# A change to a kernel

A Trainium2 kernel in Tile. Each change is traced through the code before it is run; then its result is given, and at the end why.

## The inputs

The reference program's inputs, by name, type and shape:

~~~text
x: float32 [128, 64, 128]
ctx_1024: float32 [128, 64, 128]
mask_BxSxS2_bf1: bool [128, 64, 64]
g_xattn: float32 [4]
g_ffn: float32 [4]
L0_xattn_Wq: float32 [128, 1024]
L0_xattn_Wk: float32 [128, 1024]
L0_xattn_Wv: float32 [128, 1024]
L0_xattn_Wo: float32 [1024, 128]
L0_ffn_W_sw: float32 [128, 8]
L0_ffn_b_sw: float32 [8]
L0_ffn_W1: float32 [8, 128, 512]
L0_ffn_b1: float32 [8, 512]
L0_ffn_W2: float32 [8, 512, 128]
L0_ffn_b2: float32 [8, 128]
L1_xattn_wq: float32 [128, 128]
L1_xattn_bq: float32 [128]
L1_xattn_wk: float32 [128, 128]
L1_xattn_bk: float32 [128]
L1_xattn_wv: float32 [128, 128]
L1_xattn_bv: float32 [128]
L1_xattn_wo: float32 [128, 128]
L1_xattn_bo: float32 [128]
L1_ffn_w1: float32 [512, 128]
L1_ffn_b1: float32 [512]
L1_ffn_w2: float32 [128, 512]
L1_ffn_b2: float32 [128]
L2_xattn_Wq: float32 [128, 128]
L2_xattn_bq: float32 [128]
L2_xattn_Wk: float32 [128, 128]
L2_xattn_bk: float32 [128]
L2_xattn_Wv: float32 [128, 128]
L2_xattn_bv: float32 [128]
L2_xattn_Wo: float32 [128, 128]
L2_xattn_bo: float32 [128]
L2_ffn_router_kernel_DE: float32 [128, 8]
L2_ffn_kernel_gating_EDF: float32 [8, 128, 256]
L2_ffn_kernel_up_EDF: float32 [8, 128, 256]
L2_ffn_kernel_down_EFD: float32 [8, 256, 128]
L3_xattn_Wq: float32 [128, 128]
L3_xattn_bq: float32 [128]
L3_xattn_Wk: float32 [128, 128]
L3_xattn_bk: float32 [128]
L3_xattn_Wv: float32 [128, 128]
L3_xattn_bv: float32 [128]
L3_xattn_Wo: float32 [128, 128]
L3_xattn_bo: float32 [128]
L3_ffn_Wg: float32 [128, 8]
L3_ffn_W1: float32 [8, 128, 512]
L3_ffn_b1: float32 [8, 512]
L3_ffn_W2: float32 [8, 512, 128]
L3_ffn_b2: float32 [8, 128]
~~~

## The kernel

This version passes the check below. Parts that the changes do not touch are left out, as marked.

~~~python
import math
from contextlib import ExitStack
import concourse.bass as bass
import concourse.tile as tile
from concourse import mybir
from concourse._compat import with_exitstack
from concourse.masks import make_identity
F32 = mybir.dt.float32
I32 = mybir.dt.int32
U8 = mybir.dt.uint8
AF = mybir.ActivationFunctionType
ALU = mybir.AluOpType
AX = mybir.AxisListType
WAIT = mybir.DependencyInfo(mybir.DependencyClass.Sync, mybir.DependencyReason.DATA)
PSUM = bass.MemoryType.PSUM
DRAM = bass.MemoryType.DRAM
P = 128
D = 128
S = 64
H = 16
E = 8
FF = 512
FF2 = 256
NJ = 34
LN_EPS = 1e-5
RMS_EPS = 1e-5
MAGIC = 12582912.0
ERF_SCALE = math.sqrt(2.0) / 1.41421
class Net:
    def __init__(self, ctx, tc, io, out):
        self.ctx, self.tc, self.nc, self.io, self.out = ctx, tc, tc.nc, io, out
        self.NT = io["x"].shape[0] // P
        self.T = self.NT * P
        self.CAP = self.T // E
        assert self.T % E == 0 and self.CAP % P == 0 and self.NT % 4 == 0
    def setup(self):
        nc, tc, io = self.nc, self.tc, self.io
        NT, T = self.NT, self.T
        self.const = const = self.ctx.enter_context(tc.tile_pool(name="const", bufs=1))
        self.keep = keep = self.ctx.enter_context(tc.tile_pool(name="keep", bufs=1))
        self.stat = self.ctx.enter_context(tc.tile_pool(name="stat", bufs=2))
        self.wts = self.ctx.enter_context(tc.tile_pool(name="wts", bufs=1))
        self.dram = self.ctx.enter_context(tc.tile_pool(name="dram", bufs=2, space=DRAM))
        self.x = keep.tile([P, NT, D], F32, name="x_sb")
        self.ctxT = keep.tile([P, T], F32, name="ctxT_sb")
# ... lines 46 to 55 left out
        gx = const.tile([P, 8], F32, name="gx")
        nc.sync.dma_start(gx[:, 0:4], io["g_xattn"].partition_broadcast(P))
        nc.sync.dma_start(gx[:, 4:8], io["g_ffn"].partition_broadcast(P))
        self.tg = const.tile([P, 8], F32, name="tg")
        nc.scalar.activation(self.tg, gx, AF.Tanh)
        self.ident = const.tile([P, P], F32, name="ident")
        make_identity(nc, self.ident)
        self.ones = const.tile([P, P], F32, name="ones")
        nc.gpsimd.memset(self.ones, 1.0)
        self.tri = const.tile([P, P], F32, name="tri")
        nc.gpsimd.affine_select(
            out=self.tri, in_=self.ones, compare_op=ALU.is_ge, fill=0.0,
            base=0, pattern=[[1, P]], channel_multiplier=-1,
        )
        self.sel = const.tile([P, S], F32, name="sel")
        nc.vector.tensor_add(self.sel, self.ident[:, 0:S], self.ident[:, S : 2 * S])
        hm = const.tile([P, H], F32, name="hm")
        nc.gpsimd.affine_select(
            out=hm, in_=self.ones[:, :H], compare_op=ALU.is_ge, fill=0.0,
            base=0, pattern=[[-8, H]], channel_multiplier=1,
        )
        nc.gpsimd.affine_select(
            out=hm, in_=hm, compare_op=ALU.is_ge, fill=0.0,
            base=7, pattern=[[8, H]], channel_multiplier=-1,
        )
        self.m8 = const.tile([P, 8], F32, name="m8")
        nc.vector.tensor_reduce(self.m8, hm.rearrange("p (c t) -> p c t", t=2), AX.X, ALU.add)
        m2 = const.tile([P, 2], F32, name="m2")
        nc.vector.tensor_reduce(m2, hm.rearrange("p (c t) -> p t c", t=2), AX.X, ALU.add)
        self.m2s = const.tile([P, 2], F32, name="m2s")
        nc.vector.tensor_scalar_mul(self.m2s, m2, 1.0 / math.sqrt(8.0))
        io8 = const.tile([P, E], I32, name="io8")
        nc.gpsimd.iota(io8, pattern=[[1, E]], base=0, channel_multiplier=0)
        iof = const.tile([P, E], F32, name="iof")
        nc.vector.tensor_copy(iof, io8)
        self.first = const.tile([P, E], F32, name="first")
        nc.vector.tensor_scalar(self.first, iof, -1.0, float(E), ALU.mult, ALU.add)
        self.base = const.tile([P, E], F32, name="base")
        nc.vector.tensor_scalar(self.base, iof, float(self.CAP), -1.0, ALU.mult, ALU.add)
        sp = const.tile([P, NT], I32, name="sp")
        nc.gpsimd.iota(sp, pattern=[[P, NT]], base=E * self.CAP, channel_multiplier=1)
        self.spare = const.tile([P, NT], F32, name="spare")
        nc.vector.tensor_copy(self.spare, sp)
        self.zero = const.tile([P, D], F32, name="zero")
        nc.gpsimd.memset(self.zero, 0.0)
        self.new_stats()
        for i in range(NT):
            self.tile_stats(i)
    def load(self, name, shape, view=None, tag=None):
        t = self.wts.tile(list(shape), F32, tag=tag or name, name=name)
        src = self.io[name] if view is None else view
        self.nc.sync.dma_start(t, src)
        return t
    def load_row(self, name, n):
        t = self.wts.tile([1, n], F32, tag=name, name=name + "_row")
        self.nc.sync.dma_start(t, self.io[name].unsqueeze(0))
        return t
    def load_everywhere(self, name, shape, tag=None):
        t = self.wts.tile([P, *shape], F32, tag=tag or name, name=name + "_all")
        self.nc.sync.dma_start(t, self.io[name].partition_broadcast(P))
        return t
    def slots_for(self, layer):
        self.rows_dram = self.dram.tile(
            [E * self.CAP + self.T, D], F32, tag="slots", name=f"slots{layer}"
        )
        self.cleared = []
    def clear_slots(self, i):
        rows = (E * self.CAP + self.T) // self.NT
        n = rows // P
        clear = self.nc.sync.dma_start(
            self.rows_dram[i * rows : (i + 1) * rows, :].rearrange("(n p) d -> p n d", p=P),
            self.zero.unsqueeze(1).to_broadcast([P, n, D]),
        )
        self.cleared.append(clear.ins.name)
    def new_stats(self):
        self.mv = self.stat.tile([P, self.NT, 2], F32, tag="mv", name="mv")
    def tile_stats(self, i):
        nc = self.nc
        st = self.stat.tile([P, 6], F32, tag="bn", name="bn", bufs=4)
        nc.vector.bn_stats(st, self.x[:, i, :])
        nc.vector.bn_aggr(self.mv[:, i, :], st)
    def rsqrt(self, r, v, pool, n):
        nc = self.nc
        a = pool.tile([P, n], F32, tag="rs_a", name="rs_a")
        b = pool.tile([P, n], F32, tag="rs_b", name="rs_b")
        nc.scalar.activation(a, v, AF.Sqrt)
        nc.vector.reciprocal(b, a)
        nc.vector.tensor_mul(a, b, b)
        nc.vector.tensor_mul(a, a, v)
        nc.vector.tensor_scalar(a, a, -0.5, 1.5, ALU.mult, ALU.add)
        nc.vector.tensor_mul(r, a, b)
    def begin(self):
        nc = self.nc
        v = self.stat.tile([P, self.NT], F32, tag="ve", name="ve")
        nc.vector.tensor_scalar_add(v, self.mv[:, :, 1], LN_EPS)
        self.rstd = self.stat.tile([P, self.NT], F32, tag="rstd", name="rstd")
        self.rsqrt(self.rstd, v, self.stat, self.NT)
        self.mean = self.mv
        self.new_stats()
    def norm(self, dst, i):
        self.nc.vector.tensor_scalar(
            dst, self.x[:, i, :], self.mean[:, i, 0:1], self.rstd[:, i : i + 1],
            ALU.subtract, ALU.mult,
        )
    def norm_T(self, work, psum, i0, n, dst=None, keep=None):
        nc = self.nc
        pt = psum.tile([P, n, P], F32, tag="pj", name="pxn")
        for k in range(n):
            if keep is None:
                xn = work.tile([P, D], F32, tag="xn", name="xn")
            else:
                xn = keep[:, i0 + k, :]
            self.norm(xn, i0 + k)
            nc.tensor.transpose(pt[:, k, :], xn, self.ident)
        if dst is None:
            dst = work.tile([P, n * P], F32, tag="xnT", name="xnT")
        nc.scalar.copy(dst, pt.rearrange("p n t -> p (n t)"))
        return dst
    def residual(self, i, ps, gate, stats=True):
        self.nc.vector.scalar_tensor_tensor(
            self.x[:, i, :], ps, gate, self.x[:, i, :], ALU.mult, ALU.add
        )
        if stats:
            self.tile_stats(i)
    def wide_weights(self):
        nc, io = self.nc, self.io
        self.w0_stack = ExitStack()
        pool = self.w0_stack.enter_context(self.tc.tile_pool(name="wa_w", bufs=1))
        self.w0 = {}
        for n, q in (("Wq", nc.sync), ("Wk", nc.scalar), ("Wv", nc.sync)):
            self.w0[n] = pool.tile([P, H * 64], F32, tag=n, name="L0_" + n)
            q.dma_start(self.w0[n], io["L0_xattn_" + n])
        self.w0["Wo"] = pool.tile([P, 8, D], F32, tag="Wo", name="L0_Wo")
        nc.scalar.dma_start(self.w0["Wo"], io["L0_xattn_Wo"].rearrange("(c p) e -> p c e", p=P))
    def wide_attention(self, gate):
        nc, tc = self.nc, self.tc
        self.begin()
        self.slots_for(0)
        w = self.w0
        with ExitStack() as st:
            fix = st.enter_context(tc.tile_pool(name="wa_fix", bufs=1))
            work = st.enter_context(tc.tile_pool(name="wa", bufs=2))
            ps_pj = st.enter_context(tc.tile_pool(name="wa_pj", bufs=2, space=PSUM))
            ps_sc = st.enter_context(tc.tile_pool(name="wa_sc", bufs=2, space=PSUM))
            ps_tp = st.enter_context(tc.tile_pool(name="wa_tp", bufs=2, space=PSUM))
            ps_av = st.enter_context(tc.tile_pool(name="wa_av", bufs=2, space=PSUM))
            qblk = []
            for k in range(2):
                t = fix.tile([P, 8, 2, P], F32, tag=f"qblk{k}", name=f"qblk{k}")
                nc.gpsimd.memset(t, 0.0)
                qblk.append(t)
            pools = (work, ps_pj, ps_sc, ps_tp, ps_av)
            kv = self.wide_project(0, w, qblk[0], *pools)
            for i in range(self.NT):
                self.clear_slots(i)
                a = self.wide_scores(qblk[i % 2], kv[0], *pools)
                v = kv[1]
                if i + 1 < self.NT:
                    kv = self.wide_project(i + 1, w, qblk[(i + 1) % 2], *pools)
                self.wide_values(i, gate, w, a, v, *pools)
        self.w0_stack.close()
    def wide_project(self, i, w, qb, work, ps_pj, ps_sc, ps_tp, ps_av):
        nc = self.nc
        xnT = self.norm_T(work, ps_pj, i, 1)
        tok = self.ctxT[:, i * P : (i + 1) * P]
        kT = work.tile([P, 8, P], F32, tag="kT", name="kT")
        v = work.tile([P, H * 64], F32, tag="v", name="v")
        for hf in range(2):
            cs = slice(4 * hf, 4 * hf + 4)
            pq = ps_pj.tile([P, 4, 2, S], F32, tag="pj", name="pq")
# ... lines 226 to 232 left out
            pk = ps_pj.tile([P, 4, P], F32, tag="pj", name="pk")
# ... lines 234 to 239 left out
            pv = ps_pj.tile([P, 512], F32, tag="pj", name="pv")
# ... lines 241 to 245 left out
    def wide_scores(self, qb, kT, work, ps_pj, ps_sc, ps_tp, ps_av):
        nc = self.nc
        halves = []
        for hf in range(2):
            sc = ps_sc.tile([P, 8, S], F32, tag="sc", name="sc")
# ... lines 251 to 259 left out
    def wide_values(self, i, gate, w, halves, v, work, ps_pj, ps_sc, ps_tp, ps_av):
        nc = self.nc
        aT = work.tile([P, 8, P], F32, tag="aT", name="aT")
        for hf in range(2):
            pt = ps_tp.tile([P, 4, P], F32, tag="tp", name="pt")
# ... lines 265 to 268 left out
        oT = work.tile([P, 8, P], F32, tag="oT", name="oT")
        for b in range(2):
            rows = slice(b * S, (b + 1) * S)
            po = ps_av.tile([P, 8, S], F32, tag="av", name="po")
# ... lines 273 to 281 left out
        py = ps_pj.tile([P, D], F32, tag="pj", name="py")
# ... lines 283 to 287 left out
    def softmax(self, work, sc, sums):
        nc = self.nc
        n = 8
        mx = work.tile([P, n], F32, tag="mx", name="mx", bufs=4)
        nc.vector.reduce_max(mx, sc, axis=AX.X)
        a = work.tile([P, n, S], F32, tag="a", name="a", bufs=4)
# ... lines 294 to 298 left out
        sm = work.tile([P, n], F32, tag="sm", name="sm", bufs=4)
        nc.vector.reduce_sum(sm, a, axis=AX.X)
# ... lines 301 to 303 left out
    def narrow_weights(self, layer):
        nc, io = self.nc, self.io
        up = layer != 1
        name = lambda n: f"L{layer}_xattn_{(n[0].upper() if up and n[0] == 'w' else n[0]) + n[1:]}"
        w = {}
        for n in ("wq", "wk", "wv"):
            w[n] = self.load(name(n), [P, D], tag=f"n_{n}")
        for n in ("bq", "bk"):
            w[n] = self.load(name(n), [P, 1], tag=f"n_{n}")
        w["bv"] = self.load_everywhere(name("bv"), [D], tag="n_bv")
        w["bo"] = self.wts.tile([1, D], F32, tag="n_bo", name=name("bo") + "_row")
        nc.sync.dma_start(w["bo"], io[name("bo")].unsqueeze(0))
        if layer == 2:
            w["wo"] = self.wts.tile([P, 2, D], F32, tag="n_wo2", name="wo2")
            view = io[name("wo")].rearrange("(a q) e -> q a e", q=S)
            for h in range(2):
                nc.sync.dma_start(w["wo"][h * S : (h + 1) * S], view)
        else:
            w["wo"] = self.load(name("wo"), [P, D], tag="n_wo")
        return w
    def narrow_attention(self, layer, gate, w):
        nc, tc = self.nc, self.tc
        self.begin()
        with ExitStack() as st:
            fix = st.enter_context(tc.tile_pool(name=f"na{layer}_fix", bufs=1))
            self.work = st.enter_context(tc.tile_pool(name=f"na{layer}", bufs=2))
            self.ps_pj = st.enter_context(tc.tile_pool(name=f"na{layer}_pj", bufs=2, space=PSUM))
            self.ps_sc = st.enter_context(tc.tile_pool(name=f"na{layer}_sc", bufs=2, space=PSUM))
            self.ps_tp = st.enter_context(tc.tile_pool(name=f"na{layer}_tp", bufs=2, space=PSUM))
            self.ps_av = st.enter_context(tc.tile_pool(name=f"na{layer}_av", bufs=1, space=PSUM))
            self.ps_o = st.enter_context(tc.tile_pool(name=f"na{layer}_o", bufs=1, space=PSUM))
            vblk, o = [], []
            for k in range(2):
                t = fix.tile([P, 2, 4, NJ], F32, tag=f"vblk{k}", name=f"vblk{k}")
                nc.gpsimd.memset(t, 0.0)
                nc.gpsimd.memset(t[0:S, :, :, 32:33], 1.0)
                nc.gpsimd.memset(t[S:P, :, :, 33:34], 1.0)
                vblk.append(t)
                t = fix.tile([P, 2, D], F32, tag=f"o{k}", name=f"o{k}")
                nc.gpsimd.memset(t, 0.0)
                o.append(t)
            neg = None
            if layer == 2:
                neg = fix.tile([P, 1], F32, tag="neg", name="neg")
                nc.gpsimd.memset(neg, -1e9)
            last = None
            if layer == 3:
                self.slots_for(3)
            for i in range(self.NT):
                if layer == 3:
                    self.clear_slots(i)
                if i % 4 == 0:
                    qm, kT, off = self.narrow_project(i, layer, w)
                units = self.narrow_scores(i, layer, w, qm, kT, off, vblk[i % 2], neg)
                if last is not None:
                    self.narrow_values(layer, w, gate, *last)
                last = (i, units, vblk[i % 2], o[i % 2])
            self.narrow_values(layer, w, gate, *last)
    def narrow_project(self, i, layer, w):
        nc, work = self.nc, self.work
        nb = 8
        xnT = self.norm_T(work, self.ps_pj, i, 4)
        pq = self.ps_pj.tile([P, nb, S], F32, tag="pj", name="pq")
        nc.tensor.matmul(pq, lhsT=w["wq"], rhs=xnT, start=True, stop=True)
        qm = work.tile([P, nb, 2, S], F32, tag="qm", name="qm")
# ... lines 369 to 372 left out
        pk = self.ps_pj.tile([P, 4 * P], F32, tag="pj", name="pk")
# ... lines 374 to 376 left out
        kT = work.tile([P, nb, S], F32, tag="kT", name="kT")
        nc.scalar.activation(kT.rearrange("p b k -> p (b k)"), pk, AF.Identity, bias=w["bk"])
        off = None
        if layer == 2:
            on = work.tile([P, nb, S], U8, tag="on", name="on")
# ... lines 382 to 384 left out
            off = work.tile([P, nb, S], U8, tag="off", name="off")
            nc.vector.tensor_single_scalar(off, on, 0.0, op=ALU.is_equal)
        return qm, kT, off
    def narrow_scores(self, i, layer, w, qm, kT, off, vb, neg):
        nc, work = self.nc, self.work
        b0 = 2 * (i % 4)
        kx = work.tile([P, 2, 8, S], F32, tag="kx", name="kx")
# ... lines 392 to 397 left out
        pv = self.ps_pj.tile([P, 2, 4, 2, 16], F32, tag="pj", name="pv")
# ... lines 399 to 404 left out
        bv = w["bv"].rearrange("p (j c e) -> p j c e", j=4, c=2)
# ... lines 406 to 414 left out
        for b in range(2):
            sc = self.ps_sc.tile([P, 8, S], F32, tag="sc", name="sc")
# ... lines 417 to 428 left out
    def stable(self, sc):
        nc, work = self.nc, self.work
        den = work.tile([P, 8, S], F32, tag="den", name="den")
        nc.vector.tensor_scalar(den, sc, 0.0, -1.0, ALU.min, ALU.add)
        nc.vector.reciprocal(den, den)
        a = work.tile([P, 8, S], F32, tag="a", name="a", bufs=4)
        nc.vector.scalar_tensor_tensor(a, sc, 0.0, den, ALU.max, ALU.subtract)
        return a
    def narrow_values(self, layer, w, gate, i, units, vb, o):
        nc, work = self.nc, self.work
        pav = self.ps_av.tile([P, 2, 4, NJ], F32, tag="av", name="pav")
        for b in range(2):
            af = units[b].rearrange("p c k -> p (c k)")
            pt = self.ps_tp.tile([P, 4, P], F32, tag="tp", name="pt")
            for j in range(4):
                nc.tensor.transpose(pt[:, j, :], af[:, j * P : (j + 1) * P], self.ident)
            aT = work.tile([P, 4, P], F32, tag="aT", name="aT")
# ... lines 446 to 450 left out
        pv = pav.rearrange("p b j n -> p (b j) n")
        r = work.tile([P, 8, 2], F32, tag="r", name="r")
        nc.vector.reciprocal(r, pv[:, :, 32:34])
        ov = o.rearrange("p b (j c h d) -> p (b j) c h d", j=4, c=2, h=2)
        for h in range(2):
            rows = slice(h * S, (h + 1) * S)
            nc.vector.tensor_tensor(
                ov[rows, :, :, h, :],
                pv[rows, :, 0:32].rearrange("p m (c h d) -> p m c h d", c=2, h=2)[:, :, :, h, :],
                r[rows].unsqueeze(3).to_broadcast([S, 8, 2, 8]),
                ALU.mult,
            )
        py = self.ps_o.tile([P, D], F32, tag="y", name="py")
        if layer == 2:
            oc = o.rearrange("p b (s a) -> p b a s", a=2)
            for b in range(2):
                rows = slice(b * S, (b + 1) * S)
                for a in range(2):
                    nc.tensor.matmul(
                        py[rows, :], lhsT=oc[:, b, a, :], rhs=w["wo"][:, a, :],
                        start=(a == 0), stop=False,
                    )
                nc.tensor.matmul(
                    py[rows, :], lhsT=self.ones[0:1, 0:S], rhs=w["bo"], start=False, stop=True
                )
        else:
            po = self.ps_o.tile([P, P], F32, tag="y", name="po")
            for b in range(2):
                nc.tensor.matmul(
                    po[:, b * S : (b + 1) * S], lhsT=o[:, b, :], rhs=self.sel, start=True, stop=True
                )
            oT = work.tile([P, P], F32, tag="oT", name="oT")
            nc.scalar.copy(oT, po)
            nc.tensor.matmul(py, lhsT=oT, rhs=w["wo"], start=True, stop=False)
            nc.tensor.matmul(py, lhsT=self.ones[0:1, :], rhs=w["bo"], start=False, stop=True)
        self.residual(i, py, gate)
    def router_logits(self, work, psum, wname, keep=None, keepT=None, bias=None):
        nc = self.nc
        wr = self.load(wname, [P, E], tag="router")
        lg = work.tile([P, self.NT, E], F32, tag="lg", name="lg", bufs=1)
        for i in range(0, self.NT, 4):
            dst = None if keepT is None else keepT[:, i * P : (i + 4) * P]
            xnT = self.norm_T(work, psum, i, 4, dst=dst, keep=keep)
            pl = psum.tile([P, 4, E], F32, tag="pl", name="pl")
            for k in range(4):
                nc.tensor.matmul(
                    pl[:, k, :], lhsT=xnT[:, k * P : (k + 1) * P], rhs=wr, start=True, stop=True
                )
            if bias is None:
                nc.vector.tensor_copy(lg[:, i : i + 4, :], pl)
            else:
                nc.vector.tensor_add(
                    lg[:, i : i + 4, :], pl, bias.unsqueeze(1).to_broadcast([P, 4, E])
                )
        return lg
    def each(self, t):
        return t.unsqueeze(2).to_broadcast([P, self.NT, E])
    def over(self, t):
        return t.unsqueeze(1).to_broadcast([P, self.NT, E])
    def small(self, work, name, experts=True, dtype=F32):
        shape = [P, self.NT, E] if experts else [P, self.NT]
        return work.tile(shape, dtype, tag=name, name=name, bufs=1)
    def probabilities(self, work, lg):
        nc = self.nc
        m = self.small(work, "p_m", experts=False)
        nc.vector.reduce_max(m, lg, axis=AX.X)
        nc.vector.tensor_tensor(lg, lg, self.each(m), ALU.subtract)
        nc.scalar.activation(lg, lg, AF.Exp)
        nc.vector.reduce_sum(m, lg, axis=AX.X)
        nc.vector.reciprocal(m, m)
        nc.vector.tensor_tensor(lg, lg, self.each(m), ALU.mult)
    def argmax(self, work, p, tag):
        nc = self.nc
        m = self.small(work, "am_m" + tag, experts=False)
        oh = self.small(work, "am_oh" + tag)
        k = self.small(work, "am_k", experts=False)
        nc.vector.reduce_max(m, p, axis=AX.X)
        nc.vector.tensor_tensor(oh, p, self.each(m), ALU.is_equal)
        nc.vector.tensor_tensor(oh, oh, self.over(self.first), ALU.mult)
        nc.vector.reduce_max(k, oh, axis=AX.X)
        nc.vector.tensor_tensor(oh, oh, self.each(k), ALU.is_equal)
        return m, oh
    def places(self, work, psum, oh, rows):
        nc, NT = self.nc, self.NT
# ... lines 535 to 537 left out
        ps = psum.tile([P, NT, E], F32, tag="pj", name="upto")
        nc.tensor.matmul(flat(ps), lhsT=self.tri, rhs=flat(oh), start=True, stop=True)
        pa = psum.tile([P, NT, E], F32, tag="pl", name="total")
        nc.tensor.matmul(flat(pa), lhsT=self.ones, rhs=flat(oh), start=True, stop=True)
        tot = work.tile([P, E, NT], F32, tag="pl_t", name="tot", bufs=1)
        nc.vector.tensor_copy(tot, pa.rearrange("p n e -> p e n"))
        one = work.tile([P, E, NT], F32, tag="pl_1", name="one", bufs=1)
        nc.gpsimd.memset(one, 1.0)
        acc = work.tile([P, E, NT], F32, tag="pl_a", name="acc", bufs=1)
        enf = lambda t: t.rearrange("p e n -> p (e n)")
        nc.vector.tensor_tensor_scan(enf(acc), enf(one), enf(tot), 0.0, ALU.mult, ALU.add)
        before = work.tile([P, E], F32, tag="pl_b", name="before", bufs=1)
# ... lines 550 to 560 left out
        nc.vector.reduce_sum(cnt, t, axis=AX.X)
# ... lines 562 to 566 left out
        nc.vector.reduce_sum(row, t, axis=AX.X)
# ... lines 568 to 572 left out
    def slot_weights(self, layer):
        w = {}
        io = self.io
        w["w1"] = self.wts.tile([P, E, FF], F32, tag="f_w1", name=f"L{layer}_w1")
        w["w2"] = self.wts.tile([P, E, 4, D], F32, tag="f_w2", name=f"L{layer}_w2")
        for e in range(E):
            self.nc.sync.dma_start(w["w1"][:, e], io[f"L{layer}_ffn_W1"][e])
            self.nc.sync.dma_start(
                w["w2"][:, e], io[f"L{layer}_ffn_W2"][e].rearrange("(c p) d -> p c d", p=P)
            )
        w["b1"] = self.load(f"L{layer}_ffn_b1", [P, E * 4], tag="f_b1")
        w["b2"] = self.load_everywhere(f"L{layer}_ffn_b2", [E, D], tag="f_b2")
        return w
    def slot_experts(self, layer, gate, w):
        nc, tc, NT = self.nc, self.tc, self.NT
        slots = self.rows_dram
        self.begin()
        with ExitStack() as st:
            psum = st.enter_context(tc.tile_pool(name=f"se{layer}_ps", bufs=2, space=PSUM))
            hold = st.enter_context(tc.tile_pool(name=f"se{layer}_h", bufs=1))
            xn = hold.tile([P, NT, D], F32, tag="xn_all", name="xn_all")
            rows, g = self.route(layer, gate, hold, psum, xn)
            puts = []
            for i in range(NT):
                put = nc.gpsimd.indirect_dma_start(
                    out=slots, out_offset=bass.IndirectOffsetOnAxis(ap=rows[:, i : i + 1], axis=0),
                    in_=xn[:, i, :], in_offset=None,
                )
                tc.declare_no_dep(put.ins, group=f"put{layer}", reason="rows apart")
                tc.add_to_no_dep_group(f"put{layer}", put.ins)
                puts.append(put.ins.name)
                for clear in self.cleared:
                    tc.add_manual_dep(put.ins, clear, WAIT, reason="slots are clear")
            work = st.enter_context(tc.tile_pool(name=f"se{layer}", bufs=2))
            if layer == 0:
                b1 = work.tile([P, E * 4], F32, tag="b1s", name="b1s", bufs=1)
                nc.vector.tensor_scalar_mul(b1, w["b1"], ERF_SCALE)
            for e in range(E):
                self.expert(layer, e, w, w["b1"] if layer == 3 else b1, work, psum, puts)
            for i in range(NT):
                y = work.tile([P, D], F32, tag="y", name="y", bufs=4)
                nc.gpsimd.indirect_dma_start(
                    out=y, out_offset=None, in_=slots,
                    in_offset=bass.IndirectOffsetOnAxis(ap=rows[:, i : i + 1], axis=0),
                )
                self.residual(i, y, gate if layer == 0 else g[:, i : i + 1], stats=layer == 0)
    def route(self, layer, gate, hold, psum, xn):
        nc = self.nc
        with self.tc.tile_pool(name=f"rt{layer}", bufs=2) as work:
# ... lines 622 to 639 left out
    def expert(self, layer, e, w, b1, work, psum, puts):
        nc, CAP = self.nc, self.CAP
        n = CAP // P
        view = self.rows_dram[e * CAP : (e + 1) * CAP, :].rearrange("(n p) d -> p n d", p=P)
        xe = work.tile([P, n, D], F32, tag="xe", name="xe")
        get = nc.sync.dma_start(xe, view)
        for put in puts:
            self.tc.add_manual_dep(get.ins, put, WAIT, reason="all tokens are in their slots")
        ye = work.tile([P, n, D], F32, tag="ye", name="ye")
        for t0 in range(0, n, 4):
            nt = min(4, n - t0)
            pt = psum.tile([P, nt, P], F32, tag="pj", name="pxe")
            for t in range(nt):
                nc.tensor.transpose(pt[:, t, :], xe[:, t0 + t, :], self.ident)
            xT = work.tile([P, nt * P], F32, tag="xeT", name="xeT")
            nc.vector.tensor_copy(xT, pt.rearrange("p n t -> p (n t)"))
            hT = work.tile([P, 4, nt * P], F32, tag="hT", name="hT")
            for c in range(4):
                ph = psum.tile([P, nt * P], F32, tag="ph", name="ph")
# ... lines 659 to 666 left out
            py = psum.tile([P, nt, D], F32, tag="pl", name="pye")
# ... lines 668 to 679 left out
    def ternary(self, w, work, psum):
# ... lines 681 to 683 left out
        sm = work.tile([P, 1], F32, tag="tq_s", name="tq_s", bufs=1)
        nc.vector.tensor_reduce(sm, flat, AX.X, ALU.add, apply_absolute_value=True)
        pm = psum.tile([P, 1], F32, tag="pj", name="tq_p")
        nc.tensor.matmul(pm, lhsT=self.ones, rhs=sm, start=True, stop=True)
        sc = work.tile([P, 1], F32, tag="tq_c", name="tq_c", bufs=1)
        inv = work.tile([P, 1], F32, tag="tq_i", name="tq_i", bufs=1)
# ... lines 690 to 696 left out
    def quant_scales(self, work, ss, am, n, width):
        nc = self.nc
        r = work.tile([P, n], F32, tag="q_r", name="q_r")
        nc.vector.tensor_scalar(ss, ss, 1.0 / width, RMS_EPS, ALU.mult, ALU.add)
        self.rsqrt(r, ss, work, n)
        up = work.tile([P, n], F32, tag="q_up", name="q_up")
# ... lines 703 to 707 left out
        down = work.tile([P, n], F32, tag="q_dn", name="q_dn")
        nc.vector.reciprocal(down, am)
        return up, down
    def quantise(self, v, up, down):
        nc = self.nc
        nc.vector.tensor_scalar(v, v, up, MAGIC, ALU.mult, ALU.add)
        nc.vector.tensor_scalar(v, v, -MAGIC, 127.0, ALU.add, ALU.min)
        nc.vector.tensor_scalar(v, v, -128.0, down, ALU.max, ALU.mult)
    def bit_weights(self):
        w1 = self.load("L1_ffn_w1", [P, FF])
        view = self.io["L1_ffn_w2"].rearrange("(c p) d -> p c d", p=P)
        w2 = self.load("L1_ffn_w2", [P, 4, D], view)
        return w1, w2, self.load_row("L1_ffn_b1", FF), self.load_row("L1_ffn_b2", D)
    def bit_ffn(self, gate, w):
        nc, tc, NT = self.nc, self.tc, self.NT
        G = min(16, NT)
        self.begin()
        with ExitStack() as st:
            work = st.enter_context(tc.tile_pool(name="bf", bufs=2))
            psum = st.enter_context(tc.tile_pool(name="bf_ps", bufs=2, space=PSUM))
            w1, w2, b1, b2 = w
            w1 = self.ternary(w1, work, psum)
            w2 = self.ternary(w2, work, psum)
            for i0 in range(0, NT, G):
                xn = work.tile([P, G, D], F32, tag="xn_g", name="xn_g")
                ss = work.tile([P, G], F32, tag="ss", name="ss")
                am = work.tile([P, G], F32, tag="am", name="am")
                for k in range(G):
                    self.norm(xn[:, k, :], i0 + k)
                    sq = work.tile([P, D], F32, tag="sq", name="sq")
                    nc.scalar.activation(sq, xn[:, k, :], AF.Square, accum_out=ss[:, k : k + 1])
                nc.vector.tensor_reduce(am, xn, AX.X, ALU.max, apply_absolute_value=True)
                up, down = self.quant_scales(work, ss, am, G, D)
                h = work.tile([P, G, FF], F32, tag="h", name="h", bufs=1)
                ss = work.tile([P, G], F32, tag="ss2", name="ss2")
                am = work.tile([P, G], F32, tag="am2", name="am2")
                for k in range(G):
                    self.quantise(xn[:, k, :], up[:, k : k + 1], down[:, k : k + 1])
                    pt = psum.tile([P, P], F32, tag="pt1", name="pxq")
                    nc.tensor.transpose(pt, xn[:, k, :], self.ident)
                    xT = work.tile([P, P], F32, tag="xqT", name="xqT")
                    nc.vector.tensor_copy(xT, pt)
                    ph = psum.tile([P, FF], F32, tag="ph", name="ph")
                    nc.tensor.matmul(ph, lhsT=self.ones[0:1, :], rhs=b1, start=True, stop=False)
                    nc.tensor.matmul(ph, lhsT=xT, rhs=w1, start=False, stop=True)
                    nc.scalar.activation(h[:, k, :], ph, AF.Gelu)
                    sq = work.tile([P, FF], F32, tag="sq2", name="sq2")
                    nc.scalar.activation(sq, h[:, k, :], AF.Square, accum_out=ss[:, k : k + 1])
                    nc.vector.tensor_reduce(
                        am[:, k : k + 1], h[:, k, :], AX.X, ALU.max, apply_absolute_value=True
                    )
                up, down = self.quant_scales(work, ss, am, G, FF)
                for k in range(G):
                    self.quantise(h[:, k, :], up[:, k : k + 1], down[:, k : k + 1])
                    pt = psum.tile([P, 4, P], F32, tag="pt4", name="phq")
                    for c in range(4):
                        nc.tensor.transpose(pt[:, c, :], h[:, k, c * P : (c + 1) * P], self.ident)
                    hT = work.tile([P, 4, P], F32, tag="hqT", name="hqT")
                    nc.scalar.copy(hT, pt)
                    py = psum.tile([P, D], F32, tag="pj", name="py")
                    nc.tensor.matmul(py, lhsT=self.ones[0:1, :], rhs=b2, start=True, stop=False)
                    for c in range(4):
                        nc.tensor.matmul(
                            py, lhsT=hT[:, c, :], rhs=w2[:, c, :], start=False, stop=(c == 3)
                        )
                    self.residual(i0 + k, py, gate)
    def dense_weights(self):
        io, w = self.io, {}
        gu = self.wts.tile([P, 2, E, FF2], F32, tag="f_w1", name="L2_gu")
        dn = self.wts.tile([P, E, 2, D], F32, tag="f_w2", name="L2_down")
        for e in range(E):
            self.nc.sync.dma_start(gu[:, 0, e], io["L2_ffn_kernel_gating_EDF"][e])
            self.nc.sync.dma_start(gu[:, 1, e], io["L2_ffn_kernel_up_EDF"][e])
            self.nc.sync.dma_start(
                dn[:, e], io["L2_ffn_kernel_down_EFD"][e].rearrange("(c p) d -> p c d", p=P)
            )
        return gu, dn
    def dense_experts(self, gate, w):
        nc, tc, NT = self.nc, self.tc, self.NT
        gu, dn = w
        self.begin()
        with ExitStack() as st:
            work = st.enter_context(tc.tile_pool(name="de", bufs=2))
            psum = st.enter_context(tc.tile_pool(name="de_ps", bufs=1, space=PSUM))
            xT = work.tile([P, self.T], F32, tag="xnT_all", name="xnT_all", bufs=1)
            p = self.router_logits(work, psum, "L2_ffn_router_kernel_DE", keepT=xT)
            self.probabilities(work, p)
            m1, oh1 = self.argmax(work, p, "1")
            q = self.small(work, "p2")
            nc.vector.scalar_tensor_tensor(q, oh1, -2.0, p, ALU.mult, ALU.add)
            m2, oh2 = self.argmax(work, q, "2")
            w1 = self.small(work, "w1", experts=False)
            w2 = self.small(work, "w2", experts=False)
            nc.vector.tensor_sub(w2, m2, m1)
            nc.scalar.activation(w2, w2, AF.Exp)
            nc.vector.tensor_scalar_add(w1, w2, 1.0)
            nc.vector.reciprocal(w1, w1)
            nc.vector.tensor_scalar(w1, w1, gate, None, ALU.mult)
            nc.vector.tensor_mul(w2, w2, w1)
            nc.vector.tensor_tensor(oh1, oh1, self.each(w1), ALU.mult)
            nc.vector.tensor_tensor(oh2, oh2, self.each(w2), ALU.mult)
            fw = self.small(work, "fw")
            nc.vector.tensor_add(fw, oh1, oh2)
            for i0 in range(0, NT, 4):
                xb = xT[:, i0 * P : (i0 + 4) * P]
                for e in range(E):
                    f = work.tile([P, 2, 4 * P], F32, tag="f", name="f")
                    for c in range(2):
                        cols = slice(c * P, (c + 1) * P)
                        pg = psum.tile([P, 4 * P], F32, tag="pg", name="pg", bufs=2)
                        nc.tensor.matmul(pg, lhsT=gu[:, 0, e, cols], rhs=xb, start=True, stop=True)
                        pu = psum.tile([P, 4 * P], F32, tag="pu", name="pu", bufs=2)
                        nc.tensor.matmul(pu, lhsT=gu[:, 1, e, cols], rhs=xb, start=True, stop=True)
                        s = work.tile([P, 4 * P], F32, tag="s", name="s", bufs=3)
                        nc.scalar.activation(s, pg, AF.Silu)
                        nc.vector.tensor_mul(f[:, c, :], s, pu)
                    pd = psum.tile([P, 4, D], F32, tag="pd", name="pd", bufs=2)
                    for t in range(4):
                        for c in range(2):
                            nc.tensor.matmul(
                                pd[:, t, :], lhsT=f[:, c, t * P : (t + 1) * P], rhs=dn[:, e, c, :],
                                start=(c == 0), stop=(c == 1),
                            )
                    for t in range(4):
                        self.residual(
                            i0 + t, pd[:, t, :], fw[:, i0 + t, e : e + 1], stats=(e == E - 1)
                        )
@with_exitstack
def flamingo_kernel(ctx: ExitStack, tc: tile.TileContext, io: dict, out: bass.AP):
    net = Net(ctx, tc, io, out)
    net.setup()
    xg = lambda layer: net.tg[:, layer : layer + 1]
    fg = lambda layer: net.tg[:, 4 + layer : 5 + layer]
    w_ffn = net.slot_weights(0)
    net.wide_attention(xg(0))
    w_att = net.narrow_weights(1)
    net.slot_experts(0, fg(0), w_ffn)
    w_ffn = net.bit_weights()
    net.narrow_attention(1, xg(1), w_att)
    w_att = net.narrow_weights(2)
    net.bit_ffn(fg(1), w_ffn)
    w_ffn = net.dense_weights()
    net.narrow_attention(2, xg(2), w_att)
    w_att = net.narrow_weights(3)
    net.dense_experts(fg(2), w_ffn)
    w_ffn = net.slot_weights(3)
    net.narrow_attention(3, xg(3), w_att)
    net.slot_experts(3, fg(3), w_ffn)
    ov = out.rearrange("(n p) d -> p n d", p=P)
    for i in range(0, net.NT, 4):
        tc.nc.sync.dma_start(ov[:, i : i + 4, :], net.x[:, i : i + 4, :])
def _layouts(inputs):
    import numpy as np
    a = {k: np.asarray(v) for k, v in inputs.items()}
    d = {k: v for k, v in a.items() if k not in ("x", "ctx_1024", "mask_BxSxS2_bf1")}
    d["x"] = a["x"].reshape(-1, D)
    d["ctxT"] = a["ctx_1024"].reshape(-1, D).T
    d["mask"] = a["mask_BxSxS2_bf1"].view(np.uint8)
    for n in ("wq", "wk", "wv", "wo"):
        d["L1_xattn_" + n] = a["L1_xattn_" + n].T
    for n in ("Wq", "Wk", "Wv", "Wo"):
# ... lines 869 to 873 left out
    for n in ("L0_ffn_b1", "L3_ffn_b1"):
        d[n] = a[n].reshape(E * FF // P, P).T
    return {k: np.ascontiguousarray(v) for k, v in d.items()}
def kernel(**inputs):
    import concourse.bacc as _bacc
    from concourse.bass_utils import run_bass_kernel_spmd as _run
    shape = tuple(inputs["x"].shape)
    d = _layouts(inputs)
    nc = _bacc.Bacc("TRN2", target_bir_lowering=False, num_devices=1)
    arrays, io = {}, {}
    for name, v in d.items():
        arrays[f"in_{name}_dram"] = v
        io[name] = nc.dram_tensor(
            f"in_{name}_dram", v.shape, mybir.dt.from_np(v.dtype), kind="ExternalInput"
        ).ap()
    out = nc.dram_tensor("out_0_dram", (shape[0] * shape[1], D), F32, kind="ExternalOutput").ap()
# ... lines 890 to 894 left out
~~~

## The check

Each version is built for the chip and then run in the instruction-level simulator with its race detector on. The run must end, and the outputs must be finite and agree with the reference within bounds. A version can fail by a data race, a semaphore race, a deadlock, NaN or inf, wrong values, a read of memory that it has not written, or a refusal by the build. The simulator fills memory that was never written with NaN and refuses most reads of bytes that still belong to an earlier tile. Tile gives a tile its slot at its first write; tiles of one tag take their slots in the order in which the code first writes them, while other ready work may be reordered; a deadlock over slots is found when the kernel is built.

## Change 1, to the kernel above

~~~diff
--- before.py
+++ after.py
@@ -7,6 +7,7 @@
 from concourse.masks import make_identity
 F32 = mybir.dt.float32
 I32 = mybir.dt.int32
+BF16 = mybir.dt.bfloat16
 U8 = mybir.dt.uint8
 AF = mybir.ActivationFunctionType
 ALU = mybir.AluOpType
@@ -84,6 +85,27 @@
         nc.vector.tensor_reduce(m2, hm.rearrange("p (c t) -> p t c", t=2), AX.X, ALU.add)
         self.m2s = const.tile([P, 2], F32, name="m2s")
         nc.vector.tensor_scalar_mul(self.m2s, m2, 1.0 / math.sqrt(8.0))
+        self.mc = const.tile([P, 2], F32, name="mc")
+        nc.vector.tensor_reduce(
+            self.mc, hm.rearrange("p (j c t) -> p c j t", c=2, t=2), AX.XY, ALU.add
+        )
+        self.dn = const.tile([P, 4, 2, S], F32, name="dn")
+        nc.gpsimd.memset(self.dn, -1.0)
+        for j in range(4):
+            rows = slice(32 * j, 32 * j + 32)
+            nc.gpsimd.affine_select(
+                out=self.dn[rows], in_=self.dn[rows], compare_op=ALU.is_equal, fill=0.0,
+                base=0, pattern=[[-2, 4], [-1, 2], [0, S]], channel_multiplier=1,
+            )
+        self.one3 = const.tile([P, P], BF16, name="one3")
+        nc.gpsimd.memset(self.one3, 0.0)
+        for r in (0, 32, 64):
+            nc.gpsimd.memset(self.one3[r : r + 1, :], 1.0)
+        self.mpad = []
+        for k in range(2):
+            t = const.tile([P, 4, 32], F32, name=f"mpad{k}")
+            nc.gpsimd.memset(t, 0.0)
+            self.mpad.append(t)
         io8 = const.tile([P, E], I32, name="io8")
         nc.gpsimd.iota(io8, pattern=[[1, E]], base=0, channel_multiplier=0)
         iof = const.tile([P, E], F32, name="iof")
@@ -484,6 +506,220 @@
             nc.tensor.matmul(py, lhsT=oT, rhs=w["wo"], start=True, stop=False)
             nc.tensor.matmul(py, lhsT=self.ones[0:1, :], rhs=w["bo"], start=False, stop=True)
         self.residual(i, py, gate)
+    def head_weights(self, layer):
+        nc, io = self.nc, self.io
+        up = layer != 1
+        name = lambda n: f"L{layer}_xattn_{(n[0].upper() if up and n[0] == 'w' else n[0]) + n[1:]}"
+        w = {}
+        for n in ("wq", "wk", "wv"):
+            w[n] = self.load(name(n), [P, D], tag=f"n_{n}")
+        for n in ("bq", "bk"):
+            w[n] = self.load(name(n), [P, 1], tag=f"n_{n}")
+        w["wo"] = self.wts.tile([P, D], F32, tag="n_wo", name="n_wo")
+        view = io[name("wo")].rearrange("(m t e) n -> t m e n", t=2, e=8)
+        for t in range(2):
+            nc.sync.dma_start(w["wo"][t * S : (t + 1) * S, :], view[t])
+        w["bv"] = self.load_everywhere(name("bv"), [D], tag="n_bv")
+        w["bo"] = self.load_everywhere(name("bo"), [D], tag="n_bo_all")
+        return w
+    def head_attention(self, layer, gate, w):
+        nc, tc = self.nc, self.tc
+        self.begin()
+        with ExitStack() as st:
+            fix = st.enter_context(tc.tile_pool(name=f"ha{layer}_fix", bufs=1))
+            self.work = st.enter_context(tc.tile_pool(name=f"ha{layer}", bufs=2))
+            self.ps_pj = st.enter_context(tc.tile_pool(name=f"ha{layer}_pj", bufs=2, space=PSUM))
+            self.ps_sc = st.enter_context(tc.tile_pool(name=f"ha{layer}_sc", bufs=4, space=PSUM))
+            self.ps_av = st.enter_context(tc.tile_pool(name=f"ha{layer}_av", bufs=2, space=PSUM))
+            self.vb = []
+            for k in range(2):
+                t = fix.tile([P, 32, 2, 32], F32, name=f"vb{k}")
+                nc.gpsimd.memset(t, 0.0)
+                nc.gpsimd.memset(t[0:S, :, :, 16:24], 1.0)
+                nc.gpsimd.memset(t[S:P, :, :, 24:32], 1.0)
+                self.vb.append(t)
+            w["bqm"] = fix.tile([P, 2], F32, name="bqm")
+            nc.vector.tensor_scalar(w["bqm"], self.m2s, w["bq"], None, ALU.mult)
+            w["bkm"] = fix.tile([P, 2], F32, name="bkm")
+            nc.vector.tensor_scalar(w["bkm"], self.mc, w["bk"], None, ALU.mult)
+            w["bvr"] = fix.tile([P, 2, 16, 2, 8], F32, name="bvr")
+            bv = w["bv"].rearrange("p (j c t e) -> p c j t e", j=4, c=2, t=2)
+            for n in range(4):
+                for c in range(2):
+                    nc.vector.tensor_copy(w["bvr"][:, c, 4 * n : 4 * n + 4], bv[:, c])
+            wog = fix.tile([P, D], F32, name="wog")
+            nc.vector.tensor_scalar(wog, w["wo"], gate, None, ALU.mult)
+            w["wog"] = wog
+            rest = fix.tile([P, D], F32, name="bo_rest")
+            nc.vector.tensor_scalar(rest, w["bo"], gate, None, ALU.mult)
+            w["bo3"] = fix.tile([P, 4, D], BF16, name="bo3")
+            nc.gpsimd.memset(w["bo3"], 0.0)
+            part = fix.tile([P, D], BF16, name="bo_part")
+            for r in (0, 32, 64):
+                nc.vector.tensor_copy(part, rest)
+                nc.vector.tensor_sub(rest, rest, part)
+                nc.vector.tensor_copy(
+                    w["bo3"][r : r + 1], part[r : r + 1].unsqueeze(1).to_broadcast([1, 4, D])
+                )
+            if layer == 3:
+                self.slots_for(3)
+            NH = self.NT // 2
+            late = 2 if layer == 1 else 1
+            proj, mx, aT = {}, {}, {}
+            for s in range(NH + late):
+                if s < NH:
+                    if layer == 3:
+                        self.clear_slots(2 * s)
+                        self.clear_slots(2 * s + 1)
+                    if s % 2 == 0:
+                        proj[s // 2] = self.head_project(s // 2, w)
+                    if layer == 1:
+                        mx[s] = self.head_maxima(s, *proj[s // 2])
+                    else:
+                        aT[s] = self.head_stable(s, *proj[s // 2])
+                if layer == 1 and 1 <= s <= NH:
+                    aT[s - 1] = self.head_softmax(s - 1, *proj[(s - 1) // 2], mx.pop(s - 1))
+                if s >= late:
+                    self.head_values(s - late, w, aT.pop(s - late))
+    def head_project(self, g, w):
+        nc, work = self.nc, self.work
+        i = 4 * g
+        xnT = self.norm_T(work, self.ps_pj, i, 4)
+        pq = self.ps_pj.tile([P, 8, S], F32, tag="pj", name="pq")
+        nc.tensor.matmul(pq, lhsT=w["wq"], rhs=xnT, start=True, stop=True)
+        qm = work.tile([P, 8, 2, S], F32, tag="qm", name="qm")
+        for t in range(2):
+            nc.scalar.activation(
+                qm[:, :, t, :], pq, AF.Identity, bias=w["bqm"][:, t : t + 1],
+                scale=self.m2s[:, t : t + 1],
+            )
+        pk = self.ps_pj.tile([P, 8, S], F32, tag="pj", name="pk")
+        nc.tensor.matmul(
+            pk, lhsT=w["wk"], rhs=self.ctxT[:, i * P : (i + 4) * P], start=True, stop=True
+        )
+        kx = work.tile([P, 8, 2, S], F32, tag="kx", name="kx")
+        for c in range(2):
+            nc.vector.tensor_scalar(
+                kx[:, :, c, :], pk, w["bk"], self.mc[:, c : c + 1], ALU.add, ALU.mult
+            )
+        vb = self.vb[g % 2]
+        pv = self.ps_pj.tile([P, 4, D], F32, tag="pj", name="pv")
+        for n in range(4):
+            tok = self.ctxT[:, (i + n) * P : (i + n + 1) * P]
+            nc.tensor.matmul(pv[:, n, :], lhsT=tok, rhs=w["wv"], start=True, stop=True)
+        pvv = pv.rearrange("p n (j c t e) -> p (n j) c t e", j=4, c=2, t=2)
+        vbv = vb.rearrange("p (n b j) t x -> p b n j t x", b=2, j=4)
+        for b in range(2):
+            for c in range(2):
+                src, dst = slice(b * S, (b + 1) * S), slice(c * S, (c + 1) * S)
+                nc.vector.tensor_tensor(
+                    vbv[dst, b, :, :, :, 8 * c : 8 * c + 8], pvv[src, :, c], w["bvr"][src, c], ALU.add
+                )
+        return qm, kx, vb
+    def head_maxima(self, s, qm, kx, vb):
+        nc, work = self.nc, self.work
+        b0 = 4 * (s % 2)
+        mpad = self.mpad[s % 2]
+        sc = [self.ps_sc.tile([P, 4, 2, S], F32, tag="sc", name="sa") for j in range(4)]
+        for b in range(4):
+            for j in range(4):
+                rows = slice(32 * j, 32 * j + 32)
+                nc.tensor.matmul(
+                    sc[j][:, b], lhsT=qm[rows, b0 + b], rhs=kx[rows, b0 + b], start=True, stop=True
+                )
+        for j in range(4):
+            nc.vector.reduce_max(
+                mpad[:, j, 0:8], sc[j].rearrange("p b c k -> p (b c) k"), axis=AX.X
+            )
+        pm = self.ps_av.tile([P, P], F32, tag="av", name="pm")
+        nc.tensor.transpose(pm, mpad.rearrange("p j r -> p (j r)"), self.ident)
+        mT = work.tile([P, P], F32, tag="mT", name="mT")
+        nc.scalar.copy(mT, pm)
+        return mT
+    def head_softmax(self, s, qm, kx, vb, mT):
+        nc, work = self.nc, self.work
+        b0 = 4 * (s % 2)
+        aT = work.tile([P, 4, 4, P], F32, tag="aT", name="aT")
+        sc = [self.ps_sc.tile([P, 4, P], F32, tag="sc", name="sb") for j in range(4)]
+        for b in range(4):
+            for j in range(4):
+                rows = slice(32 * j, 32 * j + 32)
+                nc.tensor.matmul(
+                    sc[j][:, b, :], lhsT=kx[rows, b0 + b], rhs=qm[rows, b0 + b],
+                    start=True, stop=False,
+                )
+            for j in range(4):
+                rows = slice(32 * j, 32 * j + 32)
+                nc.tensor.matmul(
+                    sc[j][:, b, :], lhsT=self.dn[rows, b], rhs=mT[rows, :], start=False, stop=True
+                )
+        for j in range(4):
+            nc.scalar.activation(aT[:, j], sc[j], AF.Exp)
+        return aT
+    def head_stable(self, s, qm, kx, vb):
+        nc, work = self.nc, self.work
+        b0 = 4 * (s % 2)
+        aT = work.tile([P, 4, 4, P], F32, tag="aT", name="aT")
+        sc = [self.ps_sc.tile([P, 4, P], F32, tag="sc", name="sb") for j in range(4)]
+        for b in range(4):
+            for j in range(4):
+                rows = slice(32 * j, 32 * j + 32)
+                nc.tensor.matmul(
+                    sc[j][:, b, :], lhsT=kx[rows, b0 + b], rhs=qm[rows, b0 + b],
+                    start=True, stop=True,
+                )
+        for j in range(4):
+            low = work.tile([P, 4, P], F32, tag="low", name="low", bufs=3)
+            nc.vector.tensor_scalar(low, sc[j], 0.0, -1e19, ALU.min, ALU.max)
+            nc.scalar.activation(low, low, AF.Ln, bias=1.0, scale=-1.0)
+            nc.scalar.activation(low, low, AF.Exp, scale=-1.0)
+            nc.vector.scalar_tensor_tensor(aT[:, j], sc[j], 0.0, low, ALU.max, ALU.add)
+        return aT
+    def head_values(self, s, w, aT):
+        nc, work = self.nc, self.work
+        vb = self.vb[(s // 2) % 2]
+        b0 = 4 * (s % 2)
+        pav = self.ps_av.tile([P, 4, 2, S], F32, tag="av", name="pav")
+        for b in range(4):
+            for t in range(2):
+                for j in range(4):
+                    nc.tensor.matmul(
+                        pav[32 * j : 32 * j + 32, b, t, :], lhsT=vb[:, 4 * (b0 + b) + j, t, :],
+                        rhs=aT[:, j, b, t * S : (t + 1) * S], start=True, stop=True,
+                    )
+        raw = work.tile([P, 2, 4, S], F32, tag="raw", name="raw")
+        nc.scalar.copy(raw, pav.rearrange("p b t q -> p t b q"))
+        po = self.ps_av.tile([P, 2, 2, 4, 32], F32, tag="av", name="po")
+        for i in range(2):
+            for t in range(2):
+                nc.tensor.transpose(
+                    po[:, i, t].rearrange("p j x -> p (j x)"),
+                    raw[:, t, 2 * i : 2 * i + 2, :].rearrange("p b q -> p (b q)"), self.ident,
+                )
+        pw = po.rearrange("p i t j x -> p (i t j) x")
+        r = work.tile([P, 16, 2], F32, tag="r", name="r")
+        nc.vector.reciprocal(r, pw[:, :, 16:32:8])
+        o = work.tile([P, 16, 2, 8], F32, tag="o", name="o")
+        nc.vector.tensor_tensor(
+            o, pw[:, :, 0:16].rearrange("p m (c e) -> p m c e", c=2),
+            r.unsqueeze(3).to_broadcast([P, 16, 2, 8]), ALU.mult,
+        )
+        ov = o.rearrange("p (i m) c e -> p i (m c e)", i=2)
+        pt = self.ps_av.tile([P, 2, P], F32, tag="av", name="pot")
+        for i in range(2):
+            nc.tensor.transpose(pt[:, i, :], ov[:, i, :], self.ident)
+        oT = work.tile([P, 2, P], F32, tag="oT", name="oT")
+        nc.scalar.copy(oT, pt)
+        py = self.ps_av.tile([P, 2, D], F32, tag="av", name="py")
+        nc.tensor.matmul(py, lhsT=self.one3, rhs=w["bo3"][:, 0:2, :], start=True, stop=False)
+        for i in range(2):
+            nc.tensor.matmul(
+                py[:, i, :], lhsT=oT[:, i, :], rhs=w["wog"], start=False, stop=(i == 1)
+            )
+        x = self.x[:, 2 * s : 2 * s + 2, :]
+        nc.vector.tensor_tensor(x, x, py, ALU.add)
+        for i in range(2):
+            self.tile_stats(2 * s + i)
     def router_logits(self, work, psum, wname, keep=None, keepT=None, bias=None):
         nc = self.nc
         wr = self.load(wname, [P, E], tag="router")
@@ -840,18 +1076,18 @@
     fg = lambda layer: net.tg[:, 4 + layer : 5 + layer]
     w_ffn = net.slot_weights(0)
     net.wide_attention(xg(0))
-    w_att = net.narrow_weights(1)
+    w_att = net.head_weights(1)
     net.slot_experts(0, fg(0), w_ffn)
     w_ffn = net.bit_weights()
-    net.narrow_attention(1, xg(1), w_att)
+    net.head_attention(1, xg(1), w_att)
     w_att = net.narrow_weights(2)
     net.bit_ffn(fg(1), w_ffn)
     w_ffn = net.dense_weights()
     net.narrow_attention(2, xg(2), w_att)
-    w_att = net.narrow_weights(3)
+    w_att = net.head_weights(3)
     net.dense_experts(fg(2), w_ffn)
     w_ffn = net.slot_weights(3)
-    net.narrow_attention(3, xg(3), w_att)
+    net.head_attention(3, xg(3), w_att)
     net.slot_experts(3, fg(3), w_ffn)
     ov = out.rearrange("(n p) d -> p n d", p=P)
     for i in range(0, net.NT, 4):
~~~

### Trace

1. The diff, hunk by hunk.
- Imports: `BF16` is added.
- `setup`: `mc` [128,2], `dn` [128,4,2,64], bf16 `one3`, and two `mpad` tiles [128,4,32], all in `const` (bufs=1).
- `head_weights`: the `n_*` tags are reused, `n_wo` gets permuted rows, and `n_bo_all` is new.
- `head_attention`: SBUF pools fix/work, and PSUM pools pj 2, sc 4, av 2. It makes `vb0/1`, `bqm`, `bkm`, `bvr`, `wog`, `bo_rest`, `bo3` and `bo_part`.
- `head_project`, `head_maxima`, `head_softmax`, `head_stable`, `head_values`: 32-row tiles into `sc`, 32-column tiles into `pav`.
- `flamingo_kernel`: layers 1 and 3 call the new functions. Layer 2 keeps the old ones.

2. PSUM size. 2+4+2 = 8 banks. `sc` [P,4,2,S] is 512 fp32 = 2 KiB, and `pav`, `po`, `pv` are 512 fp32 each. `py` and `pot` are 1 KiB, padded to a bank. Exactly eight fit, and each matmul output stays in one bank.

3. Do row tiles meet in one bank? The Trainium skill's PSUM page says that two row tiles of one tiling mode writing one bank × quadrant at once collide, and Tile leaves TensorE pairs to queue order. In `head_maxima`, row tile j writes only `sc[j][:, b]`, and `sc[j]` is its own tile for each j. The same holds in `head_softmax` for the score and `dn` products, and in `head_stable`. When a slot passes from `sa` to `sb` the row tile may change, but `reduce_max` or the `Exp` of the old tile must finish first. `pav[32 * j : 32 * j + 32, ...]` uses K=128 with four column tiles in separate quadrants. No collision follows.

4. Written bits. In `head_softmax`, bank j at b=0 sees `start=True, stop=False`, then the `dn` product with `start=False`. Only then comes b=1 with `start=True`. Clearing the bank's bits at b=1 hurts nothing, since b=0 is complete. In `py`, one bf16 matmul over [P,2,D] starts both halves. The two fp32 matmuls then add at i=0 and i=1 where bits are set. `stop` arrives only at i=1; the PSUM page says the last flag has no effect on the data. Both halves are sums.

5. Mask algebra. Head = 4j+2c+t, eight rows each. `m2s` selects t and carries 1/sqrt(8). `mc` reduces (j,t) with `AX.XY` and selects c. qm = (pq+bq)·m2s, kx = (pk+bk)·mc, so row group j gives head (j,c,t) for query block t and key block c. `bkm` is written and unused.

6. Maxima. `mpad[:, j, 0:8]` holds index 2b+c, and columns 8..31 stay zero from the memset. Transposed, `mT[32j+2b+c, (t,q)]` is the maximum. `dn` keeps -1 where p-2b-c == 0. Is p counted from the slice start? With `base=0` and `dn[rows]` per j, it must be relative to the operand's first partition. The Trainium skill does not say for this operation, and the code gives no contrary sign. At j=3, r=7, b=3, c=1: 7-6-1=0, kept. The product subtracts the right maximum.

7. Values. `vb` index (n b j) = 8n+4b+j equals 4·batch+j, and `head_values` reads `4 * (b0 + b) + j`, at most 31. Columns 0:8 are c=0 on partitions 0..63, 8:16 are c=1 on 64..127, and 16 and 24 are the sums. Each other entry is zero, but for the ones repeated in columns 17:24 and 25:32. `pw[:, :, 16:32:8]` picks 16 and 24. `o` columns run (t,j,c,e). `wo` row t·64+m·8+e with m=(j,c) runs the same way. The projection is aligned.

8. Operand shapes. The `vbv` output is [64,4,4,2,8] while `pvv[src, :, c]` and `bvr[src, c]` are [64,16,2,8]. Does it exceed 3-D patterns? Steps are n 512, j 64, t 32, e 1; j and t merge into 8 steps of 32, leaving three. Element counts are 1024 on each side in the same order (n,j,t,e). The `wo` DMA likewise pairs [64,128] with [8,8,128]. Whether the builder demands equal dimension lists is not shown; the printed `pq` [P,8,S] against `xnT` [P,512] shows only that matmul tolerates it. This stays a refusal risk.

9. Tags. `const.tile(..., name=f"mpad{k}")` and `fix.tile(..., name=f"vb{k}")` carry no tag in bufs=1 pools. If the default followed the Python variable `t`, the second tile would wait for the first for ever. An explicit name such as `mpad0` probably stands in place of the inferred variable name, making the tags distinct. The loop tiles of the passing code give tags explicitly, so this is a second open risk.

10. Loops, layer 1 (`late = 2`). s=0: project 0, maxima 0. s=1: maxima 1, softmax 0. s=2: project 1, maxima 2, softmax 1 (proj 0), values 0. s=4: project 2 rewrites `vb[0]` and the qm/kx slots of proj 0; softmax 1 and values 1 came at s=2 and s=3. Softmax 3 and values 2 use proj 1 and `vb[1]`. s=NH: softmax NH-1, values NH-2. s=NH+1: values NH-1. Every aT is popped once.

11. Slots. mT(s) takes the slot of mT(s-2), last read at step s-1. aT(s-1) takes that of aT(s-3), read at step s-1. In layer 3, aT(s) follows aT(s-2), also read at s-1. The `av` tiles pm, pav, po, pot, py are each copied out before a third is required. No circular wait appears.

12. Layer 3 function. `low` = min(s,0) clamped at -1e19, then Ln(1-low), then Exp of its negative: 1/(1-low), at least 1e-19. Adding max(s,0) repeats `stable`. Ln never sees a value below 1. Finite throughout, denominators positive.

13. Bias split. `part` = bf16(rest), rest -= part, three times; rows 0, 32, 64 of `bo3` hold the parts and the rest are zero. `one3` is one on the same rows. The fp32 sum restores bo·gate, and `wog` carries the gate. All `[r : r + 1]` starts are quadrant starts, and unwritten rows are zero, not NaN.

14. Engine rules. GpSimd touches only SBUF. Vector adds take at most one PSUM tensor (`pvv`, `py`). The two pointer scalars are both fp32. Row tiles at 96 are allowed by the tensor-engine page. Clears cover 2s and 2s+1 for s<NH, so all NT, and `self.cleared` is still waited on.

15. SBUF. Fix is about 20 KiB and work about 52 KiB, comparable with `wide_attention`, whose pools also hold 16 KiB of weights and 16 KiB of `qblk`. `const` grows about 3.3 KiB. No limit is evidently near.

16. Weighing. No race, wrong index or unwritten read was found. What remains is builder acceptance of unequal dimension lists and the default tag, neither shown to fail. The riskiest new access is the row-tiled scores, closed by one PSUM tile per j. The forecast is a pass.

Verdict before the run: it passes the check (chance of passing: 75 in 100).

### Result

The version passed the check.

## Why change 1 passed

A near version was refused by the build:

~~~text
ValueError: Not enough space for pool "wa" with 42.25 kb per partition, max_allocated=0 in MemoryType.SB. There was 39.09375 kb per partition left
  Pool allocated at kernel.py:226
  line 1125, in kernel: flamingo_kernel(tc, io, out)
~~~

From that version to this one:

~~~diff
--- before.py
+++ after.py
@@ -107,11 +107,4 @@
             nc.gpsimd.memset(t, 0.0)
             self.mpad.append(t)
-        self.vb = []
-        for k in range(2):
-            t = keep.tile([P, 32, 2, 32], F32, name=f"vb{k}")
-            nc.gpsimd.memset(t, 0.0)
-            nc.gpsimd.memset(t[0:S, :, :, 16:24], 1.0)
-            nc.gpsimd.memset(t[S:P, :, :, 24:32], 1.0)
-            self.vb.append(t)
         io8 = const.tile([P, E], I32, name="io8")
         nc.gpsimd.iota(io8, pattern=[[1, E]], base=0, channel_multiplier=0)
@@ -539,4 +532,11 @@
             self.ps_sc = st.enter_context(tc.tile_pool(name=f"ha{layer}_sc", bufs=4, space=PSUM))
             self.ps_av = st.enter_context(tc.tile_pool(name=f"ha{layer}_av", bufs=2, space=PSUM))
+            self.vb = []
+            for k in range(2):
+                t = fix.tile([P, 32, 2, 32], F32, name=f"vb{k}")
+                nc.gpsimd.memset(t, 0.0)
+                nc.gpsimd.memset(t[0:S, :, :, 16:24], 1.0)
+                nc.gpsimd.memset(t[S:P, :, :, 24:32], 1.0)
+                self.vb.append(t)
             w["bqm"] = fix.tile([P, 2], F32, name="bqm")
             nc.vector.tensor_scalar(w["bqm"], self.m2s, w["bq"], None, ALU.mult)
@@ -714,5 +714,7 @@
         nc.tensor.matmul(py, lhsT=self.one3, rhs=w["bo3"][:, 0:2, :], start=True, stop=False)
         for i in range(2):
-            nc.tensor.matmul(py[:, i, :], lhsT=oT[:, i, :], rhs=w["wog"], start=False, stop=True)
+            nc.tensor.matmul(
+                py[:, i, :], lhsT=oT[:, i, :], rhs=w["wog"], start=False, stop=(i == 1)
+            )
         x = self.x[:, 2 * s : 2 * s + 2, :]
         nc.vector.tensor_tensor(x, x, py, ALU.add)
~~~

The easiest place to break was SBUF space, a rule stated by the build message. The near version allocated both `vb` tiles with `keep.tile([P, 32, 2, 32], F32, ...)`. Each holds 32·2·32·4 = 8192 bytes per partition, so 16 KiB stayed reserved for the whole kernel. When `wide_attention` opened "wa", 39.09375 KiB was left for 42.25 KiB, a shortfall of 3.15625 KiB.

This version allocates them with `fix.tile(...)`, inside the `ExitStack` of `head_attention`. They therefore do not exist while "wa", `wa_w` and `wa_fix` are open. By the message's numbers, 55.09375 KiB would then be left, a margin of 12.84375 KiB (inferred; the run shows only that it fits). The pools of `head_attention` take about 20.3 KiB fixed plus 51.25 KiB of work in layer 3, after the wide pools have closed.

The near diff also changes the last `stop` to `(i == 1)`. The space message says nothing about it, so its effect is not run on its own. The Trainium skill's PSUM page says that `last_mm` has no observable effect on hardware.

The other sharp place is the row tiles. One `sc[j]` per j keeps different row tiles out of one bank, which is the PSUM page's rule. A simulator pass proves nothing about that on a chip.

The trace in hindsight. The forecast was right. Steps 3, 7, 10 and 11 carried most of it. They recount correctly on banks, head order, loop trips and slots. The space risk was only sketched in step 15: no total was formed, and it was not asked which pools are open together with "wa".

Step 8 is false in "Element counts are 1024 on each side": 4·4·2·8 and 16·2·8 are both 256 per partition.

The pass settles step 8's doubt about unequal dimension lists and step 9's guess about default tags, since the build accepted both. It barely settles step 6's guess about the partition origin in `affine_select`: a missing maximum would cancel in the softmax unless `Exp` overflowed or a row's sum underflowed to zero. No step's conclusion needed a left-out line.

To carry over. When a change adds tiles to a pool that lives for the whole kernel, add their bytes to the phase whose own pools are largest, even if that phase never uses them; tiles needed in one phase cost nothing elsewhere when that phase's pool holds them.
